# A change to a kernel

A Trainium2 kernel in Tile for eight cores. Each change is traced through the code before it is run; then its result is given, and at the end why.

## The inputs

From the reference program:

~~~python
kernel_name = 'mk_seq_postln_d1_jaxref_r8_02c4b4'
_drawn_inputs = setup_float32
def setup_float32(seed: int=0):
    np.random.seed(seed)
    _w = jnp.asarray
    def _L0_attn_setup():
        import jax, jax.numpy as jnp
        import numpy as np
        DIM = 128
        HEADS = 16
        DIM_HEAD = DIM // HEADS
        LATENT = DIM // 4
        SCALE = DIM_HEAD ** (-0.5)
        key = jax.random.key(0)
        ks = jax.random.split(key, 8)
        B, S = (2, 256)
        init = lambda k, shape, fan_in: jax.random.normal(k, shape, jnp.float32) * fan_in ** (-0.5)
        return {'x': jax.random.normal(ks[0], (B, S, DIM), jnp.float32), 'Wq': init(ks[1], (DIM, DIM), DIM), 'bq': jnp.zeros((DIM,), jnp.float32), 'Wl': init(ks[2], (DIM, LATENT), DIM), 'bl': jnp.zeros((LATENT,), jnp.float32), 'Wk': init(ks[3], (LATENT, DIM), LATENT), 'bk': jnp.zeros((DIM,), jnp.float32), 'Wv': init(ks[4], (LATENT, DIM), LATENT), 'bv': jnp.zeros((DIM,), jnp.float32), 'Wo': init(ks[5], (DIM, DIM), DIM), 'bo': jnp.zeros((DIM,), jnp.float32)}
    _L0_attn_in = _L0_attn_setup()
    def _L0_ffn_setup():
        import jax, jax.numpy as jnp
        import numpy as np
        B, L, H, E, FF, C = (4, 256, 128, 8, 512, 2)
        key = jax.random.key(0)
        ks = jax.random.split(key, 6)
        s = 0.02
        return {'x': jax.random.normal(ks[0], (B, L, H), dtype=jnp.float32), 'Wg': jax.random.normal(ks[1], (H, E), dtype=jnp.float32) * s, 'W1': jax.random.normal(ks[2], (E, H, FF), dtype=jnp.float32) * s, 'b1': jnp.zeros((E, FF), dtype=jnp.float32), 'W2': jax.random.normal(ks[3], (E, FF, H), dtype=jnp.float32) * s, 'b2': jnp.zeros((E, H), dtype=jnp.float32)}
    _L0_ffn_in = _L0_ffn_setup()
    _d = {'L0_attn_x': _L0_attn_in['x'], 'L0_attn_Wq': _L0_attn_in['Wq'], 'L0_attn_bq': _L0_attn_in['bq'], 'L0_attn_Wl': _L0_attn_in['Wl'], 'L0_attn_bl': _L0_attn_in['bl'], 'L0_attn_Wk': _L0_attn_in['Wk'], 'L0_attn_bk': _L0_attn_in['bk'], 'L0_attn_Wv': _L0_attn_in['Wv'], 'L0_attn_bv': _L0_attn_in['bv'], 'L0_attn_Wo': _L0_attn_in['Wo'], 'L0_attn_bo': _L0_attn_in['bo'], 'L0_ffn_Wg': _L0_ffn_in['Wg'], 'L0_ffn_W1': _L0_ffn_in['W1'], 'L0_ffn_b1': _L0_ffn_in['b1'], 'L0_ffn_W2': _L0_ffn_in['W2'], 'L0_ffn_b2': _L0_ffn_in['b2']}
    _x0 = _d['L0_attn_x']
    _d['L0_attn_x'] = jax.random.normal(jax.random.fold_in(jax.random.key(0), 1), (16, 256, 128), dtype=_x0.dtype)
    del _x0
    return _d
def setup_float32(seed=0):
    import zlib
    import numpy as np
    out = dict(_drawn_inputs(seed))
    spreads = {'L0_attn_bq': (0.0, 0.436),
     'L0_attn_bl': (0.0, 0.1),
     'L0_attn_bk': (0.0, 0.8),
     'L0_attn_bv': (0.0, 0.1),
     'L0_attn_bo': (0.0, 0.1),
     'L0_ffn_b1': (0.0, 0.427),
     'L0_ffn_b2': (0.0, 0.1)}
    factors = {}
    for name, (base, spread) in spreads.items():
        noise = np.random.default_rng([zlib.crc32(name.encode()), seed]).standard_normal(out[name].shape)
        drawn = base * np.exp(spread * noise) if base else spread * noise
        out[name] = jnp.asarray(drawn.astype(out[name].dtype))
    for name, factor in factors.items():
        out[name] = (out[name] * factor).astype(out[name].dtype)
    return out
def setup_inputs():
    return {k: jnp.asarray(v).astype(jnp.bfloat16) for k, v in setup_float32(0).items()}
~~~

## The kernel

This version passes the check below.

~~~python
import numpy as np
import ml_dtypes
import concourse.bass as bass
from concourse import mybir
from concourse.libnrt import CoreAddress, get_dma_mask_from_physical, logical_to_physical_core_id
BF16 = mybir.dt.bfloat16
FP16 = mybir.dt.float16
F32 = mybir.dt.float32
ALU = mybir.AluOpType
ACTF = mybir.ActivationFunctionType
AX = mybir.AxisListType
ET = mybir.EngineType
DIM = 128
NH = 16
DH = 8
LAT = 32
E = 8
FF = 512
K_SEL = 1024
EPS = 1e-5
SCALE = DH ** -0.5
NCAND = 16
SAFE = 72.0
NITER = 6
GROUPS = [list(range(8))]
def input_shard_spec():
    return {"L0_attn_x": (("core_a", "core_b", "hbm"), None, None)}
def _consts():
    p = np.arange(128)
    ident = np.eye(128, dtype=np.float32)
    heads = (p[:, None] // DH == p[None, :] // DH).astype(np.float32)
    cbf = heads.astype(ml_dtypes.bfloat16)
    cols = []
    c = p % NCAND
    offs = [2.0 * (c + 1) / 17.0 ** (i + 1) for i in range(NITER)] + [np.zeros(128)]
    cols.append(offs[0] - 1.0)
    for i in range(NITER):
        cols.append(offs[i + 1] - offs[i])
    for i in range(NITER):
        cols += [np.full(128, 2.0 / 17.0 ** (i + 1))] * NCAND
    cf = np.stack(cols, axis=1).astype(np.float32)
    cf = np.concatenate([cf, ident], axis=1).astype(np.float32)
    c16 = (p[:, None] % NCAND == np.arange(NCAND)[None, :]).astype(np.float16)
    return cbf, np.ascontiguousarray(cf), c16
def kernel(tc, ins, outs):
    nc = tc.nc
    out = outs[0]
    x_d = ins["L0_attn_x"]
    cbf_np, cf_np, c16_np = _consts()
    cbf_d = nc.inline_tensor(cbf_np, name="k_cbf")
    cf_d = nc.inline_tensor(cf_np, name="k_cf")
    c16_d = nc.inline_tensor(c16_np, name="k_c16")
    NCF = cf_np.shape[1]
    with tc.sbuf_pool(name="w", bufs=1) as wp, tc.sbuf_pool(name="work", bufs=4) as kp, \
            tc.psum_pool(name="small", bufs=1) as smp, tc.manual_schedule(engines={ET.PE, ET.Activation, ET.DVE, ET.Pool, ET.SP}):
        a2a_in = wp.tile([128, 512], F32, name="a2a_in")
        a2a_out = wp.tile([128, 512], F32, name="a2a_out")
        tau_all = wp.tile([128, 8, 1], F32, name="tau_all")
        o_mine = [wp.tile([128, 2, 128], BF16, name=f"o_mine{b}") for b in range(2)]
        o_all = [wp.tile([128, 8, 256], BF16, name=f"o_all{b}") for b in range(2)]
        with tc.collective(replica_groups=GROUPS, shared_outs=[a2a_out[:], tau_all[:], o_all[0][:], o_all[1][:]],
                           sems=5) as cc:
            s_tau, s_a2a, s_out = cc.sems[0], cc.sems[1:3], cc.sems[3:5]
            x_sb = wp.tile([128, 4, 128], BF16, name="x_sb")
            identt = wp.tile([128, 128], BF16, name="identt")
            ident = identt[:]
            heads = wp.tile([128, 128], BF16, name="heads")
            hm = wp.tile([128, NH], F32, name="hm")
            vmask = wp.tile([128, 4], F32, name="vmask")
            wl = wp.tile([128, 128], BF16, name="wl")
            wq = wp.tile([128, 128], BF16, name="wq")
            wk = wp.tile([128, 128], BF16, name="wk")
            wv = wp.tile([128, 128], BF16, name="wv")
            bl = wp.tile([128, 1], BF16, name="bl")
            bq = wp.tile([128, 1], BF16, name="bq")
            bo = wp.tile([128, 128], BF16, name="bo")
            wo = wp.tile([128, 128], BF16, name="wo")
            cf = wp.tile([128, NCF], F32, name="cf")
            m16 = wp.tile([128, NCAND], FP16, name="m16")
            wg = wp.tile([128, E], BF16, name="wg")
            wg0 = wp.tile([128, E], BF16, name="wg0")
            w1 = wp.tile([128, E, FF], BF16, name="w1")
            w10 = wp.tile([128, E, FF], BF16, name="w10")
            w2 = wp.tile([128, E, 4, 128], BF16, name="w2")
            b2z = wp.tile([128, 4, 128], BF16, name="b2z")
            dum = wp.tile([1, 8], F32, name="dum")
            onesb = wp.tile([128, 128], BF16, name="onesb")
            km = wp.tile([128, 2, 4, 256], BF16, name="km")
            nc.gpsimd.memset(identt[:], 0.0)
            nc.gpsimd.affine_select(out=identt[:], in_=identt[:], pattern=[[-1, 128]], compare_op=ALU.not_equal,
                                    fill=1.0, base=0, channel_multiplier=1)
            nc.vector.memset(onesb[:], 1.0)
            nc.vector.memset(dum[:], 0.0)
            nc.vector.memset(wl[:, LAT:128], 0.0)
            nc.vector.memset(bl[:], 0.0)
            nc.vector.memset(bl[LAT:LAT + 1, :], 1.0)
            nc.vector.memset(wk[:], 0.0)
            nc.vector.memset(wv[:], 0.0)
            nc.vector.memset(hm[:], 1.0)
            nc.vector.memset(km[:, 0], 0.0)
            def xload(eng, b):
                eng.dma_start(out=x_sb[:, 2 * b:2 * b + 2, :], in_=x_d[b].rearrange("(p i) d -> p i d", i=2))
            xload(nc.sync, 0)
            nc.scalar.dma_start(out=wl[:, 0:LAT], in_=ins["L0_attn_Wl"][:, :])
            nc.sync.dma_start(out=wq[:], in_=ins["L0_attn_Wq"][:, :])
            nc.scalar.dma_start(out=bl[0:LAT, :], in_=ins["L0_attn_bl"][:].unsqueeze(1))
            nc.sync.dma_start(out=wk[0:LAT, :], in_=ins["L0_attn_Wk"][:, :])
            nc.sync.dma_start(out=bq[:], in_=ins["L0_attn_bq"][:].unsqueeze(1))
            nc.gpsimd.dma_start(out=wk[LAT:LAT + 1, :], in_=ins["L0_attn_bk"][:].unsqueeze(0))
            xload(nc.sync, 1)
            nc.gpsimd.affine_select(out=hm[:], in_=hm[:], pattern=[[-DH, NH]], compare_op=ALU.is_ge,
                                    fill=0.0, base=0, channel_multiplier=1)
            nc.gpsimd.affine_select(out=hm[:], in_=hm[:], pattern=[[DH, NH]], compare_op=ALU.is_ge,
                                    fill=0.0, base=DH - 1, channel_multiplier=-1)
            nc.gpsimd.dma_start(out=wv[0:LAT, :], in_=ins["L0_attn_Wv"][:, :])
            nc.gpsimd.dma_start(out=wv[LAT:LAT + 1, :], in_=ins["L0_attn_bv"][:].unsqueeze(0))
            C0 = 0
            C1 = C0 + 1 + NITER
            C2 = C1 + NITER * NCAND
            identf = cf[:, C2:C2 + 128]
            nc.scalar.activation(dum[:], dum[:], ACTF.Exp)
            gbh = wp.tile([128, 128], BF16, name="gbh")
            gb = wp.tile([128, 4, E], F32, name="gb")
            mhalf = wp.tile([128, 4], F32, name="mhalf")
            half = wp.tile([128, 1], F32, name="half")
            latT = wp.tile([128, 512], BF16, name="latT")
            vaug = wp.tile([128, 4, NH, DH + 1], BF16, name="vaug")
            ht = wp.tile([128, 4, 128], BF16, name="ht")
            nc.vector.memset(vaug[:, :, :, DH:DH + 1], 1.0)
            nc.vector.memset(ht[:, :, 0:1], 1.0)
            nc.vector.memset(bo[:], 0.0)
            nc.vector.memset(gbh[:], 0.0)
            nc.gpsimd.memset(mhalf[:], -0.5)
            nc.gpsimd.memset(half[:], 0.5)
            nc.gpsimd.memset(km[:, 1], 0.0)
            nc.gpsimd.memset(b2z[:], 0.0)
            nc.gpsimd.memset(w10[0:1, :, :], 0.0)
            nc.sync.dma_start(out=wo[:], in_=ins["L0_attn_Wo"][:, :])
            nc.sync.dma_start(out=bo[0:1, :], in_=ins["L0_attn_bo"][:].unsqueeze(0))
            nc.sync.dma_start(out=cf[:], in_=cf_d[:, :])
            nc.sync.dma_start(out=heads[:], in_=cbf_d[:, :])
            nc.sync.dma_start(out=m16[:], in_=c16_d[:, :])
            nc.sync.dma_start(out=wg[:], in_=ins["L0_ffn_Wg"][:, :])
            nc.sync.dma_start(out=wg0[:], in_=ins["L0_ffn_Wg"][0:1, :].broadcast_to([128, E]))
            W1 = ins["L0_ffn_W1"]
            nc.sync.dma_start(out=w1[0:1, :, :], in_=ins["L0_ffn_b1"][:, :].unsqueeze(0))
            for g in range(2):
                es = slice(4 * g, 4 * g + 4)
                nc.sync.dma_start(out=w1[1:128, es, :], in_=W1[es, 1:128, :].rearrange("e h f -> h e f"))
                nc.sync.dma_start(out=w10[1:128, es, :],
                                  in_=W1[es, 0:1, :].rearrange("e h f -> h e f").broadcast_to([127, 4, FF]))
            for g in range(2):
                es = slice(4 * g, 4 * g + 4)
                nc.sync.dma_start(out=w2[:, es], in_=ins["L0_ffn_W2"][es].rearrange("e (c p) h -> p e c h", p=128))
            for t in range(4):
                nc.sync.dma_start(out=b2z[8 * t:8 * t + 8, t, :], in_=ins["L0_ffn_b2"][:, :])
            xT = wp.tile([128, 512], BF16, name="xT")
            qT = wp.tile([128, 512], BF16, name="qT")
            qm = wp.tile([128, 2, 4, 256], BF16, name="qm")
            hT = wp.tile([128, 4, 128], BF16, name="hT")
            def tok(b):
                return slice(b * 256, (b + 1) * 256)
            pools = {}
            def ps_pool(tag):
                return pools.get(tag, smp)
            def warm(n, tag):
                w_ps = ps_pool(tag).tile([128, 128], F32, name="w_ps", tag=tag)
                for _ in range(n):
                    nc.tensor.matmul(w_ps[:], lhsT=onesb[:], rhs=onesb[:], start=True, stop=True)
            def proj_x(b, tag):
                t_ps = smp.tile([128, 256], BF16, name="t_ps", tag=tag)
                for i in range(2):
                    nc.tensor.transpose(t_ps[:, i * 128:(i + 1) * 128], x_sb[:, 2 * b + i, :], ident)
                nc.vector.tensor_copy(xT[:, tok(b)], t_ps[:])
            def proj_lat(b, tag):
                lat_ps = smp.tile([128, 256], F32, name="lat_ps", tag=tag)
                nc.tensor.matmul(lat_ps[:], lhsT=wl[:], rhs=xT[:, tok(b)], start=True, stop=True)
                nc.vector.tensor_scalar(latT[:, tok(b)], lat_ps[:], bl[:], None, op0=ALU.add)
            def mul_q(b, dst):
                nc.tensor.matmul(dst, lhsT=wq[:], rhs=xT[:, tok(b)], start=True, stop=True)
            def proj_q(b, dst, eng):
                if eng is nc.scalar:
                    nc.scalar.activation(qT[:, tok(b)], dst, ACTF.Identity, bias=bq[:])
                else:
                    nc.vector.tensor_scalar(qT[:, tok(b)], dst, bq[:], None, op0=ALU.add)
            def proj_k(b, dst):
                nc.tensor.matmul(dst, lhsT=wk[:], rhs=latT[:, tok(b)], start=True, stop=True)
            def rows_k(b, src, r, eng):
                rows = slice(32 * r, 32 * r + 32)
                if eng is nc.scalar:
                    nc.scalar.copy(km[rows, b, r, :], src[rows, :])
                else:
                    nc.vector.tensor_copy(km[rows, b, r, :], src[rows, :])
            def mask_q(b, v):
                nc.vector.tensor_scalar(qm[:, b, v, :], qT[:, tok(b)], vmask[:, v:v + 1], None, op0=ALU.mult)
            def proj_v(b, tag):
                v_ps = smp.tile([128, 2, 128], F32, name="v_ps", tag=tag)
                for i in range(2):
                    t = 2 * b + i
                    nc.tensor.matmul(v_ps[:, i, :], lhsT=latT[:, t * 128:(t + 1) * 128], rhs=wv[:],
                                     start=True, stop=True)
                nc.vector.tensor_copy(vaug[:, 2 * b:2 * b + 2, :, 0:DH],
                                      v_ps[:].rearrange("p t (h d) -> p t h d", h=NH))
            UNITS = [(b, jb, rp, vp) for b in range(2) for rp in range(2) for vp in range(2) for jb in range(2)]
            s_tiles, p_tiles, pvs = {}, {}, {}
            def scores(g):
                b, jb, rp, vp = UNITS[g]
                s_ps = (tp if g % 3 == 2 else up).tile([128, 2, 2, 256], F32, name="s_ps", tag="t" if g % 3 == 2 else "u")
                s_tiles[g] = s_ps
                for ri in range(2):
                    nc.tensor.matmul(s_ps[:, ri], lhsT=km[:, b, 2 * rp + ri, jb * 128:(jb + 1) * 128],
                                     rhs=qm[:, b, 2 * vp:2 * vp + 2, :], start=True, stop=True)
            def expo(g):
                pt = kp.tile([128, 2, 2, 256], BF16, name="pt")
                p_tiles[g] = pt
                nc.scalar.activation(pt[:], s_tiles.pop(g)[:], ACTF.Exp, scale=SCALE)
            def pvmul(g):
                b, jb, rp, vp = UNITS[g]
                blk = 2 * b + jb
                first = g % 8 == 0
                if first:
                    pvs[b] = smp.tile([128, 2, NH, DH + 1], F32, name="pv", tag="B" if b == 0 else "A")
                pv, pt = pvs[b], p_tiles.pop(g)
                for ri in range(2):
                    for vi in range(2):
                        h = 4 * (2 * rp + ri) + 2 * vp + vi
                        for ib in range(2):
                            nc.tensor.matmul(pv[:, ib, h, :], lhsT=pt[:, ri, vi, ib * 128:(ib + 1) * 128],
                                             rhs=vaug[:, blk, h, :], start=first, stop=(jb == 1),
                                             skip_group_check=True)
                            first = False
            ats, ys, mvs, rss, bnd_ps = {}, {}, {}, {}, {}
            at_all = wp.tile([128, 2, 2, 128], BF16, name="at_all")
            def att_norm(b, rp, n=1):
                pv, H2 = pvs[b], n * NH // 2
                hs = slice(rp * NH // 2, rp * NH // 2 + H2)
                rec = kp.tile([128, 2, H2], F32, name="rec")
                nc.vector.reciprocal(rec[:], pv[:, :, hs, DH])
                nc.vector.tensor_tensor(at_all[:, b].rearrange("p i (h d) -> p i h d", h=NH)[:, :, hs, :],
                                        pv[:, :, hs, 0:DH],
                                        rec[:].unsqueeze(3).broadcast_to([128, 2, H2, DH]), op=ALU.mult)
            def att_res(b, tag):
                yx = ps_pool(tag).tile([128, 272], F32, name="y_ps", tag=tag)
                bnd_ps[b] = yx
                y_ps = yx[:, 0:256].rearrange("p (i d) -> p i d", i=2)
                ys[b] = y_ps
                for i in range(2):
                    nc.tensor.matmul(y_ps[:, i, :], lhsT=ident, rhs=x_sb[:, 2 * b + i, :], start=(i == 0), stop=False,
                                     skip_group_check=True)
                    nc.tensor.matmul(y_ps[:, i, :], lhsT=onesb[:], rhs=bo[:], start=False, stop=False,
                                     skip_group_check=True)
            def att_T(b, tag):
                aT_ps = ps_pool(tag).tile([128, 2, 128], BF16, name="aT_ps", tag=tag)
                for i in range(2):
                    nc.tensor.transpose(aT_ps[:, i, :], at_all[:, b, i, :], ident)
                aT = kp.tile([128, 2, 128], BF16, name="aT")
                nc.vector.tensor_copy(aT[:], aT_ps[:])
                ats[b] = aT
            def att_out(b):
                aT = ats.pop(b)
                for i in range(2):
                    nc.tensor.matmul(ys[b][:, i, :], lhsT=aT[:, i, :], rhs=wo[:], start=False, stop=True,
                                     skip_group_check=True)
            def ln_stats(src, key):
                n = len(src)
                st = kp.tile([128, n, 6], F32, name="st")
                mv = kp.tile([128, n, 2], F32, name="mv")
                for i in range(n):
                    nc.vector.bn_stats(st[:, i, :], src[i])
                for i in range(n):
                    nc.vector.bn_aggr(mv[:, i, :], st[:, i, :])
                ve = kp.tile([128, n], F32, name="ve")
                nc.vector.tensor_scalar(ve[:], mv[:, :, 1], EPS, None, op0=ALU.add)
                rs = kp.tile([128, n], F32, name="rs")
                nc.gpsimd.tensor_tensor(rs[:], ve[:], mhalf[:, 0:n], op=ALU.pow)
                mvs[key], rss[key] = mv, rs
            def att_ln(b):
                ln_stats([ys[b][:, i, :] for i in range(2)], b)
            def att_ht(b):
                for i in range(2):
                    nc.vector.tensor_scalar(ht[:, 2 * b + i, 1:128], ys[b][:, i, 1:128], mvs[b][:, i, 0:1],
                                            rss[b][:, i:i + 1], op0=ALU.subtract, op1=ALU.mult)
            h0 = wp.tile([128, 4], BF16, name="h0")
            def att_h0(b):
                for i in range(2):
                    nc.vector.tensor_scalar(h0[:, 2 * b + i:2 * b + i + 1], ys[b][:, i, 0:1], mvs[b][:, i, 0:1],
                                            rss[b][:, i:i + 1], op0=ALU.subtract, op1=ALU.mult)
            def put_h0(b):
                nc.gpsimd.tensor_copy(ht[:, 2 * b:2 * b + 2, 0], h0[:, 2 * b:2 * b + 2])
            def ht_T(b, tag):
                hT_ps = ps_pool(tag).tile([128, 2, 128], BF16, name="hT_ps", tag=tag)
                for i in range(2):
                    nc.tensor.transpose(hT_ps[:, i, :], ht[:, 2 * b + i, :], ident)
                nc.vector.tensor_copy(hT[:, 2 * b:2 * b + 2, :], hT_ps[:])
            hTf = hT[:].rearrange("p t k -> p (t k)")
            def logits(b, tag):
                l_ps = ps_pool(tag).tile([128, 256], F32, name="l_ps", tag=tag)
                nc.tensor.matmul(l_ps[:], lhsT=wgr[:].rearrange("p e c -> p (e c)"), rhs=hTf[:, tok(b)],
                                 start=True, stop=True)
                nc.vector.tensor_copy(a2a_in[:, tok(b)], l_ps[:])
            lt = wp.tile([128, 4, E], F32, name="lt")
            lts = {}
            def logits_T(b):
                if b == 0:
                    lts[0] = smp.tile([128, 4, E], F32, name="lt_ps", tag="B")
                for t in (2 * b, 2 * b + 1):
                    nc.tensor.matmul(lts[0][:, t, :], lhsT=hT[:, t, :], rhs=wgp[:], start=True, stop=True)
                if b == 1:
                    nc.vector.tensor_copy(lt[:], lts[0][:])
            wgp = wp.tile([128, E], BF16, name="wgp")
            wgr = wp.tile([128, E, NCAND], BF16, name="wgr")
            w1p = wp.tile([128, E, FF], BF16, name="w1p")
            sq = wp.tile([128, E], BF16, name="sq")
            bnd2 = wp.tile([128, 1], F32, name="bnd2")
            bnd = wp.tile([128, 1], F32, name="bnd")
            off = wp.tile([128, 1 + NITER], F32, name="off")
            stp = wp.tile([128, NITER, NCAND + 1], F32, name="stp")
            def prep_gate():
                nc.vector.tensor_sub(wgp[:], wg[:], wg0[:])
                nc.vector.tensor_copy(wgr[:], wgp[:].unsqueeze(2).broadcast_to([128, E, NCAND]))
                nc.vector.tensor_mul(sq[:], wg[:], wg[:])
            def prep_norm():
                nrm = bnd_ps[0][:, 264:264 + E]
                nc.tensor.matmul(nrm, lhsT=onesb[:], rhs=sq[:], start=False, stop=True, skip_group_check=True)
                nc.vector.tensor_reduce(bnd2[:], nrm, axis=AX.X, op=ALU.max)
                nc.vector.tensor_scalar(bnd2[:], bnd2[:], 128.0 * 1.05, 1e-12, op0=ALU.mult, op1=ALU.add)
                nc.gpsimd.tensor_tensor(bnd[:], bnd2[:], half[:], op=ALU.pow)
            def prep_steps():
                nc.vector.tensor_scalar(off[:], cf[:, C0:C1], bnd[:], None, op0=ALU.mult)
                nc.vector.tensor_scalar(stp[:, :, 0:NCAND], cf[:, C1:C2].rearrange("p (i c) -> p i c", c=NCAND),
                                        bnd[:], None, op0=ALU.mult)
            def prep_w1(e):
                nc.gpsimd.tensor_sub(w1p[:, e, :], w1[:, e, :], w10[:, e, :])
            FU = [(b, e) for b in range(2) for e in range(E)]
            u_tiles, h_tiles, y2s = {}, {}, {}
            ysb = wp.tile([128, E, 4, 128], BF16, name="ysb")
            def ffn1(f, half_):
                b, e = FU[f]
                if half_ == 0 and f not in u_tiles:
                    u_tiles[f] = up.tile([128, 4, 256], F32, name="u_ps", tag="u")
                for c in (2 * half_, 2 * half_ + 1):
                    nc.tensor.matmul(u_tiles[f][:, c, :], lhsT=w1p[:, e, c * 128:(c + 1) * 128], rhs=hTf[:, tok(b)],
                                     start=True, stop=True)
            def gelu(f):
                hid = kp.tile([128, 4, 256], BF16, name="hid")
                h_tiles[f] = hid
                nc.scalar.activation(hid[:], u_tiles.pop(f)[:], ACTF.Gelu)
            def ffn2(f, i):
                b, e = FU[f]
                if i == 0:
                    y2s[f] = yp.tile([128, 2, 128], F32, name="y2", tag="y2")
                hid = h_tiles[f]
                for c in range(4):
                    nc.tensor.matmul(y2s[f][:, i, :], lhsT=hid[:, c, i * 128:(i + 1) * 128], rhs=w2[:, e, c, :],
                                     start=(c == 0), stop=(c == 3))
            def ffn_ev(f):
                b, e = FU[f]
                y2 = y2s.pop(f)
                if f in GATED and f not in EV_ACT:
                    for i in range(2):
                        nc.vector.tensor_scalar(ysb[:, e, 2 * b + i, :], y2[:, i, :], gb[:, 2 * b + i, e:e + 1],
                                                None, op0=ALU.mult)
                elif f in GATED:
                    for i in range(2):
                        nc.scalar.activation(ysb[:, e, 2 * b + i, :], y2[:, i, :], ACTF.Copy,
                                             scale=gb[:, 2 * b + i, e:e + 1])
                elif f in EV_ACT:
                    nc.scalar.copy(ysb[:, e, 2 * b:2 * b + 2, :], y2[:])
                else:
                    nc.vector.tensor_copy(ysb[:, e, 2 * b:2 * b + 2, :], y2[:])
            cmp = wp.tile([128, 512], FP16, name="cmp")
            srch = {"cand": off[:, 0:1]}
            def send_logits(b):
                inc = cc.remote_dma_broadcast_einops(a2a_out[:, tok(b)], a2a_in[:, tok(b)], remote_sem=s_a2a[b],
                                                     rearrange="R (S c) f -> S (R c) f")
                cc.wait_inc(s_a2a[b], inc, acquire=[a2a_out[:, tok(b)]])
            def search_init():
                n_ps = smp.tile([128, NCAND + 1], F32, name="n_ps", tag="A")
                nc.vector.memset(n_ps[:, NCAND:NCAND + 1], 1e9)
                srch["n"] = n_ps
            def search_first(b):
                if b == 0:
                    srch["cnt2"] = kp.tile([128, 2], FP16, name="cnt2")
                with nc.allow_low_precision(reason="counts up to 512 are exact in fp16"):
                    nc.vector.tensor_scalar(cmp[:, tok(b)], a2a_out[:, tok(b)], srch["cand"], 0.0, op0=ALU.is_ge,
                                            op1=ALU.add, accum_out=srch["cnt2"][:, b:b + 1])
                if b == 0:
                    nc.vector.tensor_add(stp[:, 0, NCAND:NCAND + 1], srch["cand"], off[:, 1:2])
            def search_count(it):
                cnt = kp.tile([128, 1], FP16, name="cnt")
                with nc.allow_low_precision(reason="counts up to 512 are exact in fp16"):
                    nc.vector.tensor_scalar(cmp[:], a2a_out[:], srch["cand"], 0.0, op0=ALU.is_ge, op1=ALU.add,
                                            accum_out=cnt[:])
                srch["cnt"] = cnt
                nc.vector.tensor_add(stp[:, it, NCAND:NCAND + 1], srch["cand"], off[:, it + 1:it + 2])
            def search_sum(it):
                parts = [srch["cnt2"][:, 0:1], srch["cnt2"][:, 1:2]] if it == 0 else [srch["cnt"][:]]
                for k, c in enumerate(parts):
                    nc.tensor.matmul(srch["n"][:, 0:NCAND], lhsT=c.broadcast_to([128, 128]), rhs=m16[:],
                                     start=(k == 0), stop=(k == len(parts) - 1))
            def search_update(it):
                ge = kp.tile([128, NCAND + 1], F32, name="ge")
                cand = kp.tile([128, 1], F32, name="cand")
                nc.vector.scalar_tensor_tensor(ge[:], srch["n"][:], float(K_SEL) - 0.5, stp[:, it, :],
                                               op0=ALU.is_ge, op1=ALU.mult, accum_out=cand[:])
                srch["cand"] = cand[:]
            def search_send():
                inc = cc.remote_dma_broadcast_einops(tau_all[:], srch["cand"], remote_sem=s_tau,
                                                     repeat="R p f -> S p R f")
                cc.wait_inc(s_tau, inc, acquire=[tau_all[:]])
            sg = wp.tile([128, 4, E], F32, name="sg")
            gT = wp.tile([128, 128], BF16, name="gT")
            zs = {}
            def gate_sig():
                nc.scalar.activation(sg[:], lt[:], ACTF.Tanh, scale=0.5)
                nc.vector.tensor_scalar(sg[:], sg[:], 0.5, 0.5, op0=ALU.mult, op1=ALU.add)
            def gates():
                gm = wp.tile([128, 4, E], F32, name="gm")
                nc.vector.tensor_tensor(gm[:], lt[:], tau_all[:].rearrange("p r f -> p (r f)").unsqueeze(1).broadcast_to([128, 4, E]), op=ALU.is_ge)
                nc.vector.tensor_tensor(gb[:], gm[:], sg[:], op=ALU.mult)
                nc.gpsimd.tensor_copy(gbh[:, 0:32].rearrange("p (t e) -> p t e", e=E), gb[:])
            def gates_T():
                gT_ps = smp.tile([128, 128], BF16, name="gT_ps", tag="A")
                nc.tensor.transpose(gT_ps[:], gbh[:], ident)
                nc.vector.tensor_copy(gT[:], gT_ps[:])
            dgs = {}
            def diag(t, e, eng):
                dg = dgp.tile([128, 128], BF16, name="dg", tag=f"dg{t}_{e}")
                dgs[t, e] = dg
                if eng == "v":
                    nc.vector.tensor_scalar(dg[:], ident, gb[:, t, e:e + 1], None, op0=ALU.mult)
                elif eng == "p":
                    nc.gpsimd.tensor_scalar(dg[:], ident, gb[:, t, e:e + 1], 1.0, op0=ALU.mult, op1=ALU.mult)
                else:
                    nc.scalar.activation(dg[:], ident, ACTF.Copy, scale=gb[:, t, e:e + 1])
            def comb_start(b, i, tag):
                if tag == "u":
                    zs[b, i] = up.tile([128, 4, 256], F32, name="z_ps", tag="u")[:, 0, 0:128]
                    first = True
                else:
                    if tag not in zs:
                        zs[tag] = smp.tile([128, 2, 128], F32, name="z_ps", tag=tag)
                        first = True
                    else:
                        first = False
                    zs[b, i] = zs[tag][:, i, :]
                nc.tensor.matmul(zs[b, i], lhsT=ident, rhs=ht[:, 2 * b + i, :], start=first, stop=False,
                                 skip_group_check=True)
            def comb_bias(b, i):
                nc.tensor.matmul(zs[b, i], lhsT=gT[:], rhs=b2z[:, 2 * b + i, :], start=False, stop=False,
                                 skip_group_check=True)
            def comb(b, i, e, last):
                t = 2 * b + i
                lhsT = ident if 8 * b + e in GATED else dgs[t, e][:]
                nc.tensor.matmul(zs[b, i], lhsT=lhsT, rhs=ysb[:, e, t, :], start=False, stop=last,
                                 skip_group_check=True)
            def final_act():
                nm = kp.tile([128, 2], F32, name="nm")
                nc.vector.tensor_scalar(nm[:], mvs["z0"][:, :, 0], -1.0, None, op0=ALU.mult)
                nb = kp.tile([128, 2], F32, name="nb")
                nc.gpsimd.tensor_tensor(nb[:], nm[:], rss["z0"][:], op=ALU.mult)
                for i in range(2):
                    nc.scalar.activation(o_mine[0][:, i, :], zs[0, i], ACTF.Identity, scale=rss["z0"][:, i:i + 1],
                                         bias=nb[:, i:i + 1])
            def final(i):
                nc.vector.tensor_scalar(o_mine[1][:, i, :], zs[1, i], mvs["z1", i][:, 0, 0:1], rss["z1", i][:],
                                        op0=ALU.subtract, op1=ALU.mult)
            def phys(arm, r):
                return logical_to_physical_core_id(arm.logical - arm.logical % 8 + r, arm.node_id_4)
            def deliver(b):
                ov = out[:, :, :].rearrange("(r b) (p i) d -> b p r (i d)", r=8, b=2, i=2)[b]
                mine = o_mine[b][:].rearrange("p t h -> p (t h)")
                engines = [ET.Pool, ET.SP] if b == 0 else [ET.Pool, ET.SP, ET.Activation]
                for arm in tc.SwitchCoreId(engines, n=512):
                    me = arm.logical % 8
                    if me == 0:
                        inc = sum(get_dma_mask_from_physical(phys(arm, r), phys(arm, 0)).bit_count()
                                  for r in range(1, 8))
                        if b == 0:
                            nc.sync.dma_start(out=ov[:, 0], in_=mine)
                            cc.wait_inc(s_out[b], inc, acquire=[o_all[b][:]])
                            nc.sync.dma_start(out=ov[:, 1:8], in_=o_all[b][:, 1:8])
                        else:
                            nc.scalar.dma_start(out=ov[:, 0], in_=mine)
                            cc.wait_inc(s_out[b], inc, acquire=[o_all[b][:]])
                            nc.sync.dma_start(out=ov[:, 1:5], in_=o_all[b][:, 1:5])
                            nc.scalar.dma_start(out=ov[:, 5:8], in_=o_all[b][:, 5:8])
                    else:
                        to = CoreAddress.from_physical(phys(arm, 0))
                        cc.remote_dma(o_all[b][:, me, :], mine, remote_sem=s_out[b], pid=to.pnc, routing_id=to.rid,
                                      dma_engine_mask=get_dma_mask_from_physical(phys(arm, me), phys(arm, 0)))
            mk = wp.tile([128, 2], F32, name="mk")
            flag = wp.tile([1, 1], mybir.dt.int32, name="flag")
            def k_max(b, src):
                nc.vector.tensor_reduce(mk[:, b:b + 1], src, axis=AX.X, op=ALU.max, apply_absolute_value=True)
            prod = wp.tile([128, 1], BF16, name="prod")
            overs = wp.tile([128, 1], BF16, name="overs")
            def bound_prod():
                mq = wp.tile([128, 1], F32, name="mq")
                nc.vector.tensor_reduce(mq[:], qT[:], axis=AX.X, op=ALU.max, apply_absolute_value=True)
                nc.vector.scalar_tensor_tensor(prod[:], mk[:, 0:1], mk[:, 1:2], mq[:], op0=ALU.max, op1=ALU.mult)
            def bound_heads():
                hs = bnd_ps[0][:, 256:257]
                nc.tensor.matmul(hs, lhsT=heads[:], rhs=prod[:], start=False, stop=True, skip_group_check=True)
                nc.vector.tensor_scalar(overs[:], hs, SAFE / SCALE, None, op0=ALU.is_gt)
            def bound_flag():
                n_over = bnd_ps[0][0:1, 258:259]
                nc.tensor.matmul(n_over, lhsT=overs[:], rhs=onesb[:, 0:1], start=False, stop=True,
                                 skip_group_check=True)
                nc.vector.tensor_copy(flag[:], n_over)
            def attention_max():
                with tc.For_i(0, 2, 1) as b, tc.For_i(0, 2, 1) as i, tc.For_i(0, 4, 1) as r:
                    s_ps = up.tile([128, 4, 256], F32, name="sx_ps", tag="u")
                    for v in range(4):
                        nc.tensor.matmul(s_ps[:, v, :],
                                         lhsT=qm[:].rearrange("p b v t -> p (b v t)")[
                                             :, bass.ds(b * 1024 + i * 128 + v * 256, 128)],
                                         rhs=km[:].rearrange("p b r t -> p (b r t)")[
                                             :, bass.ds(b * 1024 + r * 256, 256)], start=True, stop=True)
                    nm = xp.tile([128, 4], F32, name="nm")
                    nc.vector.tensor_reduce(nm[:], s_ps[:], axis=AX.X, op=ALU.max)
                    nc.vector.tensor_scalar(nm[:], nm[:], -SCALE, None, op0=ALU.mult)
                    px = xp.tile([128, 4, 256], BF16, name="px")
                    for v in range(4):
                        nc.scalar.activation(px[:, v, :], s_ps[:, v, :], ACTF.Exp, scale=SCALE, bias=nm[:, v:v + 1])
                    t_ps = yp.tile([128, 8, 128], BF16, name="tx_ps", tag="y2")
                    for k in range(8):
                        nc.tensor.transpose(t_ps[:, k, :], px[:, k // 2, (k % 2) * 128:(k % 2 + 1) * 128], ident)
                    pT = xp.tile([128, 8, 128], BF16, name="pT")
                    nc.vector.tensor_copy(pT[:], t_ps[:])
                    o_ps = yp.tile([128, 4, DH + 1], F32, name="ox_ps", tag="y2")
                    D1 = DH + 1
                    for k in range(8):
                        nc.tensor.matmul(o_ps[:, k // 2, :], lhsT=pT[:, k, :],
                                         rhs=vaug[:].rearrange("p t h d -> p (t h d)")[
                                             :, bass.ds(b * (2 * NH * D1) + r * (4 * D1)
                                                        + ((k % 2) * NH + k // 2) * D1, D1)],
                                         start=(k % 2 == 0), stop=(k % 2 == 1))
                    nc.vector.tensor_copy(
                        pvs[1][:].rearrange("p i h d -> p (i h d)")[
                            :, bass.ds(i * (NH * D1) + r * (4 * D1), 4 * D1)].rearrange("p (h d) -> p h d", d=D1),
                        o_ps[:])
                    rx = xp.tile([128, 4], F32, name="rx")
                    nc.vector.reciprocal(rx[:], o_ps[:, :, DH])
                    nc.vector.tensor_tensor(
                        at_all[:].rearrange("p b i f -> p (b i f)")[
                            :, bass.ds(b * 256 + i * 128 + r * 32, 32)].rearrange("p (h d) -> p h d", d=DH),
                        o_ps[:, :, 0:DH], rx[:].unsqueeze(2).broadcast_to([128, 4, DH]), op=ALU.mult)
            with tc.psum_pool(name="up", bufs=2) as up, tc.sbuf_pool(name="dgp", bufs=1) as dgp:
                with tc.psum_pool(name="tp", bufs=1) as tp:
                    warm(16, "B")
                    proj_x(0, "A")
                    q0 = up.tile([128, 256], F32, name="q0", tag="u")
                    k0 = tp.tile([128, 256], F32, name="k0", tag="t")
                    warm(4, "B")
                    proj_lat(0, "A")
                    nc.vector.tensor_reduce(vmask[:], hm[:].rearrange("p (r v) -> p v r", v=4), axis=AX.X, op=ALU.add)
                    mul_q(0, q0[:])
                    proj_q(0, q0[:], nc.scalar)
                    warm(4, "B")
                    proj_k(0, k0[:])
                    rows_k(0, k0, 0, nc.scalar)
                    rows_k(0, k0, 1, nc.scalar)
                    mask_q(0, 0)
                    mask_q(0, 1)
                    warm(7, "B")
                    scores(0)
                    scores(1)
                    rows_k(0, k0, 2, nc.vector)
                    rows_k(0, k0, 3, nc.vector)
                    mask_q(0, 2)
                    mask_q(0, 3)
                    k_max(0, k0[:])
                    proj_v(0, "A")
                    proj_x(1, "B")
                    qk1 = {}
                    def side(g):
                        if g == 0:
                            proj_lat(1, "A")
                        elif g == 1:
                            t = smp.tile([128, 2, 256], F32, name="qk1", tag="A")
                            qk1["k"] = t[:, 1, :]
                            mul_q(1, t[:, 0, :])
                            proj_k(1, t[:, 1, :])
                            proj_q(1, t[:, 0, :], nc.vector)
                            for v in range(2):
                                mask_q(1, v)
                            for r in range(2):
                                rows_k(1, t[:, 1, :], r, nc.vector)
                        elif g == 2:
                            for r in range(2, 4):
                                rows_k(1, qk1["k"], r, nc.vector)
                            k_max(1, qk1["k"])
                            for v in range(2, 4):
                                mask_q(1, v)
                        elif g == 5:
                            proj_v(1, "A")
                            bound_prod()
                            prep_w1(0)
                            prep_w1(1)
                            prep_w1(2)
                        elif g == 6:
                            prep_gate()
                        elif g == 7:
                            att_norm(0, 0, 2)
                        elif g == 8:
                            att_T(0, "B")
                        elif g == 9:
                            att_res(0, "B")
                            att_out(0)
                            bound_heads()
                            att_ln(0)
                        elif g == 10:
                            bound_flag()
                            prep_w1(3)
                        elif g == 11:
                            prep_norm()
                            att_norm(1, 0)
                            att_ht(0)
                            att_h0(0)
                            prep_steps()
                            prep_w1(4)
                    for g in range(15):
                        expo(g)
                        if g + 2 < 16:
                            scores(g + 2)
                        pvmul(g)
                        side(g)
                        if g == 13:
                            over = nc.values_load(flag[:], engines=[ET.PE, ET.Activation, ET.DVE, ET.Pool, ET.SP])
                yp_scope = tc.psum_pool(name="yp", bufs=2, reuse_waits="tile")
                yp = yp_scope.__enter__()
                pools["y2"] = yp
                ht_T(0, "y2")
                expo(15)
                warm(7, "y2")
                pvmul(15)
                ffn1(0, 0)
                ffn1(0, 1)
                with tc.sbuf_pool(name="xp", bufs=2) as xp:
                    with tc.If(over != 0, preferred_fallthrough_block=False):
                        attention_max()
                        att_T(0, "y2")
                        att_res(0, "y2")
                        att_out(0)
                        att_ln(0)
                        att_ht(0)
                        att_h0(0)
                        ht_T(0, "y2")
                        ffn1(0, 0)
                        ffn1(0, 1)
                nc.scalar.activation(dum[:], dum[:], ACTF.Gelu)
                GATED = {12, 13, 14, 15}
                EV_AT = {0: 1.6, 5: 1.45, 9: 1.5, 13: .85}
                EV_ACT = {3, 7, 11, 12, 14, 15}
                ev = []
                def at(t, fn, *a):
                    ev.append((t, len(ev), fn, a))
                T0, TF = 3.4, 1.1
                at(-1, att_norm, 1, 1)
                at(0.8, att_T, 1, "A")
                at(0.85, att_res, 1, "B")
                at(1.5, att_out, 1)
                at(0.9, ffn1, 1, 0)
                at(1.8, ffn1, 1, 1)
                at(1.6, att_ln, 1)
                at(2.1, logits, 0, "A")
                at(3.0, send_logits, 0)
                at(3.3, att_ht, 1)
                at(4.85, ht_T, 1, "A")
                at(5.3, logits, 1, "A")
                at(5.5, send_logits, 1)
                at(5.45, search_first, 0)
                at(3.31, att_h0, 1)
                at(5.45, put_h0, 0)
                at(5.45, put_h0, 1)
                at(5.51, search_init)
                at(2.1, prep_w1, 5)
                at(2.2, prep_w1, 6)
                at(2.3, prep_w1, 7)
                at(9.5, logits_T, 0)
                at(11.3, logits_T, 1)
                at(14.2, gate_sig)
                TS, TI = 7.25, 1.5
                SUM_AT = [.74, .67, .8, .74, .74, .7]
                at(TS, search_first, 1)
                for it in range(NITER):
                    if it:
                        at(TS + TI * it, search_count, it)
                    at(TS + TI * it + SUM_AT[it], search_sum, it)
                    at(TS + TI * it + 1.15, search_update, it)
                TE = TS + TI * NITER
                at(TE, search_send)
                TG = TE + .6
                at(TG, gates)
                for f in range(16):
                    base = T0 + TF * f
                    at(base - 1.0, gelu, f)
                    if f + 2 < 16:
                        at(base, ffn1, f + 2, 0)
                        at(base + .26, ffn1, f + 2, 1)
                    at(base + .53, ffn2, f, 0)
                    at(base + .79, ffn2, f, 1)
                    at(base + (1.4 if f in EV_ACT else EV_AT.get(f, 1.1)), ffn_ev, f)
                def diags(b, e0, e1, engs):
                    k = 0
                    for e in range(e0, e1):
                        if 8 * b + e in GATED:
                            continue
                        for i in range(2):
                            diag(2 * b + i, e, engs[k % len(engs)])
                            k += 1
                at(TG + .3, diags, 0, 0, 3, "vpv")
                at(TG + .35, gates_T)
                at(T0 + TF * 12 + 1.15, diags, 0, 3, 6, "vpv")
                at(T0 + TF * 12 + 1.2, diags, 0, 6, 8, "vpv")
                at(T0 + TF * 13 + 1.2, diags, 1, 0, 4, "vpvpvp")
                TC = T0 + TF * 15 + .5
                at(TG, comb_start, 1, 0, "B")
                for i in range(2):
                    at(TC - .05, comb_start, 0, i, "A")
                for e in range(8):
                    for i in range(2):
                        at(TC, comb, 0, i, e, e == 7)
                for i in range(2):
                    at(TC - .02, comb_bias, 0, i)
                TZ = TC + 1
                at(TC + .5, comb_start, 1, 1, "u")
                at(TZ, ln_stats, [(0, 0), (0, 1)], "z0")
                at(TZ + .01, final_act)
                for i in range(2):
                    for k, e in enumerate([0, 1, 2, 4, 5, 3, 6, 7]):
                        at(TZ + .1 + .5 * i, comb, 1, i, e, k == 7)
                    at(TZ + .05 + .5 * i, comb_bias, 1, i)
                    at(TZ + .2 + .5 * i, ln_stats, [(1, i)], ("z1", i))
                at(TZ + .4, deliver, 0)
                at(TZ + 2.3, final, 0)
                at(TZ + 2.3, final, 1)
                ev.sort(key=lambda q: (q[0], q[1]))
                for _, _, fn, a in ev:
                    if fn is ln_stats:
                        a = ([zs[k] for k in a[0]], a[1])
                    fn(*a)
                deliver(1)
                yp_scope.__exit__(None, None, None)
~~~

## The check

Each version is built for the chip and then run in the instruction-level simulator with its race detector on. The run must end, and the outputs must be finite and agree with the reference within bounds. A version can fail by a data race, a semaphore race, a deadlock, NaN or inf, wrong values, a read of memory that it has not written, or a refusal by the build. The simulator fills memory that was never written with NaN and refuses most reads of bytes that still belong to an earlier tile. Tile gives a tile its slot at its first write; tiles of one tag take their slots in the order in which the code first writes them, while other ready work may be reordered; a deadlock over slots is found when the kernel is built. The race detector takes semaphore waits and drains, with what follows from them, as order. Queue order serves between TensorE's matmuls and transposes, except in the row-tile case below; on another engine it does not order a compute instruction's write after an earlier compute instruction's read, whatever the distance. It also counts as data races, when nothing orders them, two engines on one PSUM bank and 32-partition quadrant, reads included; two matmuls from different row tiles of one tiling mode into one bank and quadrant; and two Pool instructions in which different Q7 cores both read or both write the same 16 partitions, the cores being counted from each operand's start partition. A wait on an engine's compute instruction covers its earlier compute instructions. Most reads of SBUF or PSUM bytes last written under another tensor's name are refused, padding included.

## Change 1, to the kernel above

~~~diff
--- before.py
+++ after.py
@@ -411,8 +411,9 @@
             sg = wp.tile([128, 4, E], F32, name="sg")
             gT = wp.tile([128, 128], BF16, name="gT")
             zs = {}
+            def gate_tanh():
+                nc.scalar.activation(sg[:], lt[:], ACTF.Tanh, scale=0.5)
             def gate_sig():
-                nc.scalar.activation(sg[:], lt[:], ACTF.Tanh, scale=0.5)
                 nc.vector.tensor_scalar(sg[:], sg[:], 0.5, 0.5, op0=ALU.mult, op1=ALU.add)
             def gates():
                 gm = wp.tile([128, 4, E], F32, name="gm")
@@ -650,58 +651,58 @@
                         ffn1(0, 0)
                         ffn1(0, 1)
                 nc.scalar.activation(dum[:], dum[:], ACTF.Gelu)
-                GATED = {12, 13, 14, 15}
-                EV_AT = {0: 1.6, 5: 1.45, 9: 1.5, 13: .85}
+                GATED = {11, 12, 13, 14, 15}
                 EV_ACT = {3, 7, 11, 12, 14, 15}
                 ev = []
                 def at(t, fn, *a):
                     ev.append((t, len(ev), fn, a))
-                T0, TF = 3.4, 1.1
+                def base(f):
+                    return (2.82, 3.87, 5.2)[f] if f < 3 else 6.3 + 1.065 * (f - 3)
                 at(-1, att_norm, 1, 1)
                 at(0.8, att_T, 1, "A")
                 at(0.85, att_res, 1, "B")
+                at(0.9, ffn1, 1, 0)
                 at(1.5, att_out, 1)
-                at(0.9, ffn1, 1, 0)
+                at(1.6, att_ln, 1)
                 at(1.8, ffn1, 1, 1)
-                at(1.6, att_ln, 1)
                 at(2.1, logits, 0, "A")
-                at(3.0, send_logits, 0)
-                at(3.3, att_ht, 1)
-                at(4.85, ht_T, 1, "A")
-                at(5.3, logits, 1, "A")
-                at(5.5, send_logits, 1)
-                at(5.45, search_first, 0)
-                at(3.31, att_h0, 1)
-                at(5.45, put_h0, 0)
-                at(5.45, put_h0, 1)
-                at(5.51, search_init)
                 at(2.1, prep_w1, 5)
                 at(2.2, prep_w1, 6)
                 at(2.3, prep_w1, 7)
-                at(9.5, logits_T, 0)
-                at(11.3, logits_T, 1)
-                at(14.2, gate_sig)
-                TS, TI = 7.25, 1.5
-                SUM_AT = [.74, .67, .8, .74, .74, .7]
-                at(TS, search_first, 1)
+                at(2.5, send_logits, 0)
+                at(3.3, att_ht, 1)
+                at(3.31, att_h0, 1)
+                at(4.95, ht_T, 1, "A")
+                at(5.7, logits, 1, "A")
+                at(5.75, search_first, 0)
+                at(5.76, put_h0, 0)
+                at(5.76, put_h0, 1)
+                at(5.8, send_logits, 1)
+                at(5.81, search_init)
+                COUNT_AT = [7.4, 8.45, 9.6, 10.9, 12.25, 13.55]
+                SUM_AT = [8.1, 9.2, 10.5, 11.7, 13.0, 14.5]
+                UPDATE_AT = [8.3, 9.42, 10.72, 12.05, 13.35, 14.72]
                 for it in range(NITER):
-                    if it:
-                        at(TS + TI * it, search_count, it)
-                    at(TS + TI * it + SUM_AT[it], search_sum, it)
-                    at(TS + TI * it + 1.15, search_update, it)
-                TE = TS + TI * NITER
-                at(TE, search_send)
-                TG = TE + .6
+                    at(COUNT_AT[it], *((search_count, it) if it else (search_first, 1)))
+                    at(SUM_AT[it], search_sum, it)
+                    at(UPDATE_AT[it], search_update, it)
+                at(9.3, logits_T, 0)
+                at(11.75, logits_T, 1)
+                at(13.0, gate_tanh)
+                at(14.8, search_send)
+                at(14.9, gate_sig)
+                TG = 15.6
                 at(TG, gates)
+                EV_AT = {0: 5.55, 1: 5.85, 2: 6.35, 4: 9.15, 5: 10.3, 6: 11.6, 8: 12.95, 9: 14.25, 10: 15.0,
+                         13: base(13) + .85}
                 for f in range(16):
-                    base = T0 + TF * f
-                    at(base - 1.0, gelu, f)
+                    at(base(f) - 1.0, gelu, f)
                     if f + 2 < 16:
-                        at(base, ffn1, f + 2, 0)
-                        at(base + .26, ffn1, f + 2, 1)
-                    at(base + .53, ffn2, f, 0)
-                    at(base + .79, ffn2, f, 1)
-                    at(base + (1.4 if f in EV_ACT else EV_AT.get(f, 1.1)), ffn_ev, f)
+                        at(base(f), ffn1, f + 2, 0)
+                        at(base(f) + .26, ffn1, f + 2, 1)
+                    at(base(f) + .53, ffn2, f, 0)
+                    at(base(f) + .79, ffn2, f, 1)
+                    at(EV_AT.get(f, base(f) + 1.4), ffn_ev, f)
                 def diags(b, e0, e1, engs):
                     k = 0
                     for e in range(e0, e1):
@@ -711,25 +712,23 @@
                             diag(2 * b + i, e, engs[k % len(engs)])
                             k += 1
                 at(TG + .3, diags, 0, 0, 3, "vpv")
-                at(TG + .35, gates_T)
-                at(T0 + TF * 12 + 1.15, diags, 0, 3, 6, "vpv")
-                at(T0 + TF * 12 + 1.2, diags, 0, 6, 8, "vpv")
-                at(T0 + TF * 13 + 1.2, diags, 1, 0, 4, "vpvpvp")
-                TC = T0 + TF * 15 + .5
+                at(TG + .9, gates_T)
+                at(TG + .91, diags, 0, 3, 8, "vpv")
+                at(base(13) + 1.0, diags, 1, 0, 3, "vpvpvp")
                 at(TG, comb_start, 1, 0, "B")
-                for i in range(2):
-                    at(TC - .05, comb_start, 0, i, "A")
+                TC = base(14) + .4
+                for i in range(2):
+                    at(TC, comb_start, 0, i, "A")
+                    at(TC + .01, comb_bias, 0, i)
                 for e in range(8):
                     for i in range(2):
-                        at(TC, comb, 0, i, e, e == 7)
-                for i in range(2):
-                    at(TC - .02, comb_bias, 0, i)
-                TZ = TC + 1
-                at(TC + .5, comb_start, 1, 1, "u")
-                at(TZ, ln_stats, [(0, 0), (0, 1)], "z0")
-                at(TZ + .01, final_act)
-                for i in range(2):
-                    for k, e in enumerate([0, 1, 2, 4, 5, 3, 6, 7]):
+                        at(TC + .02, comb, 0, i, e, e == 7)
+                at(TC + 1, ln_stats, [(0, 0), (0, 1)], "z0")
+                at(TC + 1.01, final_act)
+                TZ = base(15) + 1.45
+                at(TZ, comb_start, 1, 1, "u")
+                for i in range(2):
+                    for k, e in enumerate([0, 1, 3, 4, 5, 2, 6, 7]):
                         at(TZ + .1 + .5 * i, comb, 1, i, e, k == 7)
                     at(TZ + .05 + .5 * i, comb_bias, 1, i)
                     at(TZ + .2 + .5 * i, ln_stats, [(1, i)], ("z1", i))
~~~

### Trace

1. The diff, hunk by hunk.
 - `gate_sig` is split: `gate_tanh` (ACT, `sg` from `lt`) and `gate_sig` (DVE, `sg` in place).
 - `GATED` gains 11; `T0, TF` become a function `base(f)`; `EV_AT` becomes absolute times.
 - Times change for attention tail, logits, sends, search (`COUNT_AT`, `SUM_AT`, `UPDATE_AT`), `logits_T`, `search_send` and `gates`. This touches tags A and B, `s_a2a` and `s_tau`.
 - The ffn loop is retimed: tags u and y2, `hid`, `ysb`.
 - Diags, `gates_T`, `comb_start`, `comb_bias`, `comb`, layer norm and final are retimed, and the e order for b=1 changes. Tags A, B, u and `dg`.

2. Names first. `T0`, `TF`, `TS`, `TI`, `TE` have no user left; the surviving lines use `TG` and `TZ` (among them `deliver` at `TZ + .4`, `final` at `TZ + 2.3`). `base` is defined before `EV_AT` calls `base(13)`. `at(COUNT_AT[it], *((search_count, it) if it else (search_first, 1)))` unpacks to a function and one argument. Nothing is undefined.

3. Base values: 2.82, 3.87, 5.2, 6.3, 7.365, 8.43, 9.495, 10.56, 11.625, 12.69, 13.755, 14.82, 15.885, 16.95, 18.015, 19.08. The emission order is the sort order, and the engines are manually scheduled, so each consumer must be emitted after its producer, and each slot's release is best emitted before its next taker.

4. Tag y2, two slots. Tile f is first written by `ffn2(f, 0)` at base+.53, and is safe with `ffn_ev(f-2)` emitted earlier; otherwise PE would wait on a later reader, and would hang if that reader itself sits behind PE work that comes after the write. Eviction times: 5.55, 5.85, 6.35, 7.7, 9.15, 10.3, 11.6, 11.96, 12.95, 14.25, 15.0, 16.22, 17.285, 17.8, 19.415, 20.48. First writes from f=2: 5.73 (after 5.55), 6.83 (5.85), 7.895 (6.35), 8.96 (7.7), 10.025 (9.15), 11.09 (10.3), 12.155 (11.6), 13.22 (11.96), 14.285 (12.95), 15.35 (14.25), 16.415 (15.0), 17.48 (16.22), 18.545 (17.285), 19.61 (17.8). All hold; the tightest is f=2 at 0.18.

5. Does any eviction precede its own `ffn2(f, 1)` at base+.79? f=0: 3.61 against 5.55. f=2: 5.99 against 6.35. f=8: 12.415 against 12.95. f=10: 14.545 against 15.0. f=13: 17.74 against 17.8. None does.

6. Tag u, two slots. `ffn1(f+2, 0)` at base(f) follows `gelu(f)` at base(f)-1. First trip: `gelu(0)` 1.82, `ffn1(2)` 2.82. f=1: its halves at 0.9 and 1.8 precede `gelu(1)` at 2.87. Last: `ffn1(15)` at 16.95 after `gelu(13)` at 15.95. `comb_start(1, 1, "u")` at 20.53 comes after `gelu(14)` 17.015 and `gelu(15)` 18.08. `ffn1(8)` at 9.495 needs `hT` of b=1 from `ht_T` at 4.95, and `ffn1(5)` at 6.3 needs `prep_w1(5)` at 2.1. `hid` has four slots: `gelu(4)` at 6.365 follows `ffn2(0, 1)` at 3.61.

7. Tag A, one slot: `aT_ps` 0.8, `l_ps` 2.1, `hT_ps` 4.95, `l_ps` 5.7, `n_ps` 5.81, `gT_ps` 16.5, z at 18.415. The first four are evacuated within their own functions. `n_ps` is last read by `search_update(5)` at 14.72, before 16.5. Tag B: `y_ps` at 0.85 is last read by `att_h0(1)` at 3.31; `lt_ps` at 9.3 is copied out by `logits_T(1)` at 11.75; z at 15.6. The slots follow one another without a cycle.

8. The search. Triples of count, sum, update: 7.4, 8.1, 8.3; 8.45, 9.2, 9.42; 9.6, 10.5, 10.72; 10.9, 11.7, 12.05; 12.25, 13.0, 13.35; 13.55, 14.5, 14.72. Strictly rising, so every count reads the prior `cand`. Step 0's column `stp[:, 0, 16]` is written in `search_first(0)` at 5.75; both `cnt2` columns exist before 8.1. `cand` has four slots: the fifth reuses the first, last read at 8.45. Send at 14.8 follows 14.72.

9. Could the exchange hang across cores? Order is `logits(0)` 2.1, `send_logits(0)` 2.5, `logits(1)` 5.7, `search_first(0)` 5.75, `put_h0` 5.76, `send_logits(1)` 5.8. DVE blocks at 5.75 for the peers' first half, which each peer sends from work emitted earlier. The second send needs the DVE copy at 5.7, ahead of the blocking read. Even if Pool holds the wait, `prep_w1(5..7)` at 2.1 to 2.3 is already queued. Each of `s_a2a[0]`, `s_a2a[1]`, `s_tau` still has one send and one wait, so no other increment can meet a wait.

10. `put_h0` overwrites the ones column of `ht`. Is `ht_T(1)` still earlier? 4.95 against 5.76: yes, so row 0 of `hT` stays one for the b1 bias. `comb_start` at 15.6 and later reads the real h0.

11. The gates. `lt` is complete at 11.75, `gate_tanh` at 13.0, `gate_sig` at 14.9 across ACT to DVE on a tracked tile, `gates` at 15.6 after the tau wait at 14.8. The Trainium skill requires a semaphore for a cross-engine dependency, and `sg` is an ordinary tile whose accesses get one. The first gated eviction is f=11 at 16.22, after `gb`.

12. f=11 is b=1, e=3, in both `GATED` and `EV_ACT`, so it takes `nc.scalar.activation(... ACTF.Copy, scale=gb[...])`: PSUM input, SBUF output, a [128, 1] SBUF scale. ScalarE may read PSUM, and f=12, 14, 15 have the same form. `comb(1, i, 3)` then uses `ident`, since 8+3 is in `GATED`; no `dgs[t, 3]` for b=1 is looked up. Is the gate applied exactly once? Yes.

13. Diags: b=0 e 0..2 at 15.9, e 3..7 at 16.51, all eight before `comb(0)` at 18.435. b=1 e 0..2 at 17.95, before 20.63. Together with e 3..7 gated this covers all eight, and [0, 1, 3, 4, 5, 2, 6, 7] names each once with e=7 last.

14. Accumulation bits in bank A: both `comb_start(0, i)` come at 18.415, the first with start=True, then the biases at 18.425. One clear, then first writes overwrite on clear bits, which matches the PSUM rule in the Trainium skill. B's tile is started once, u's once at 20.53 before `comb_bias(1, 1)` at 21.08. `gT` (16.5) precedes every bias.

15. Tail: `ysb` f=15 at 20.48 before 20.63. `ln_stats` z0 at 19.415 after the b=0 combs, `final_act` 19.425, `deliver(0)` 20.93. z1 statistics at 20.73 and 21.23 each follow their combs; `final` at 22.83. DVE statistics and ACT reads of bank A are chained through `nm`, `rss` and `nb`. SBUF only loses two `dg` tiles.

16. Forecast: no misplaced producer or slot was met. The riskiest new access is f=11's gated ACT eviction, closed by `gates` at 15.6 ahead of 16.22 and by `f in GATED` serving both `ffn_ev` and `comb`. The version should pass.

Verdict before the run: it passes the check (chance of passing: 92 in 100).

### Result

The version passed the check.

## Why change 1 passed

A near version read memory that it had not written, or went out of bounds:

~~~text
concourse.bass_interp.WorkerFailure: Worker process crashed during simulation: 1 (exit code 1), 2 (exit code 1), 3 (exit code 1), 4 (exit code 1), 5 (exit code 1), 6 (exit code 1), 7 (exit code 1), 8 (exit code 1)
Worker 1 raised RuntimeError: Attempt to read data for sbuf tensor ysb_214 (id: 59) accessed memory that's uninitialized
(The other workers' errors are in this exception's `raised`, and on stderr.)
~~~

From that version to this one:

~~~diff
--- before.py
+++ after.py
@@ -726,5 +726,5 @@
                 at(TC + 1, ln_stats, [(0, 0), (0, 1)], "z0")
                 at(TC + 1.01, final_act)
-                TZ = base(15) + 1
+                TZ = base(15) + 1.45
                 at(TZ, comb_start, 1, 1, "u")
                 for i in range(2):
~~~

The deciding producer and reader at the tail are `ffn_ev(15)` and `comb(1, 0, 7)`. Here f=15 is (1, 7), so the eviction writes `ysb[:, 7, 2, :]` and `ysb[:, 7, 3, :]`. It has no entry in `EV_AT`, so `EV_AT.get(f, base(f) + 1.4)` puts it at 19.08 + 1.4 = 20.48.

`TZ = base(15) + 1.45` is 20.53, and `at(TZ + .1 + .5 * i, comb, ...)` puts the first b=1 combine at 20.63, which is 0.15 later.

In the near version `base(15) + 1` gives 20.08 and the i=0 combine lands at 20.18, before 20.48. Code sorted that way reads the slice before any line has written it, so no dependency on the write can exist. The message "ysb_214 ... accessed memory that's uninitialized" fits; it names no slice, but `comb(1, 0, 7)` is the only `ysb` read sorted before its write, since every other eviction comes by 19.415 and the i=1 combine at 20.68 already follows 20.48.

The rule comes from the check and the message: a read must follow a write in the emitted order. The kernel before the change kept it with `TZ = TC + 1`: combine at 21.5, eviction at 21.3.

On a chip the near version would likely multiply stale SBUF bytes into the output; not run.

The trace in hindsight. The forecast was right. Step 15 decided it: "`ysb` f=15 at 20.48 before 20.63", recounted as 19.08 + 1.4 against 19.08 + 1.45 + .1.

Step 16 ranked f=11's gated eviction as riskiest; that place has 0.62 between 15.6 and 16.22, while the pair in step 15 has 0.15 and is the one the near version broke.

Step 9 left open whether Pool holds the wait: `cc.wait_inc` by default executes nothing itself and makes this core's later accesses to the `acquire` buffers wait, so that doubt closes. The pass also settles the y2 order in step 4, whose closest pair is 5.55 before 5.73.

To carry over. When a kernel's emission order comes from sorted times and a change retimes them, compute for each tile slice the last producer's time and the first reader's time, above all at the tail, where the last eviction and the first combine nearly meet.
